# A change to a kernel

A Trainium2 kernel in Tile for eight cores. Each change is traced through the code before it is run; then its result is given, and at the end why.

## The inputs

From the reference program:

~~~python
kernel_name = 'mk_xattn_ffn_d1_seqx_r2_6e580a'
~~~

The reference program's inputs, by name, type and shape, before any split over the cores:

~~~text
x: bfloat16 [4, 2048, 512]
ctx_1024: bfloat16 [4, 154, 512]
L0_xattn_Wq: bfloat16 [512, 512]
L0_xattn_bq: bfloat16 [512]
L0_xattn_Wk: bfloat16 [512, 512]
L0_xattn_bk: bfloat16 [512]
L0_xattn_Wv: bfloat16 [512, 512]
L0_xattn_bv: bfloat16 [512]
L0_xattn_Wo: bfloat16 [512, 512]
L0_xattn_bo: bfloat16 [512]
L0_ffn_w1: bfloat16 [2048, 512]
L0_ffn_conv_w: bfloat16 [2048, 1, 3]
L0_ffn_conv_b: bfloat16 [2048]
L0_ffn_w2: bfloat16 [512, 2048]
~~~

## The kernel

This version passes the check below. Lines that stand in the diff are not repeated here, as marked.

~~~python
import numpy as np
import ml_dtypes
import concourse.bass as bass
import concourse.tile as tile
from concourse import mybir
from concourse.libnrt import PhysicalAddress, get_dma_mask_from_physical, logical_to_physical_core_id
BF = mybir.dt.bfloat16
F32 = mybir.dt.float32
I16 = mybir.dt.int16
ALU = mybir.AluOpType
ACTF = mybir.ActivationFunctionType
AX = mybir.AxisListType
PSUM = bass.MemoryType.PSUM
NT = 8
D = 512
H = 16
S = 154
HID = 2048
ISQ = 1.0 / float(np.sqrt(32.0))
GROUPS = [list(range(8))]
def input_shard_spec():
    b = ("core_a", "core_b")
    return {
        "x": (b, "hbm", None),
        "ctx_1024": (b, None, None),
        "L0_ffn_w1": (("core_a", "core_b", "hbm"), None),
        "L0_ffn_w2": (None, ("core_a", "core_b", "hbm")),
    }
def _tables():
    tab = np.zeros((8, 128, 128 + 160 + 64), np.float32)
    p = np.arange(128)[:, None]
# ... lines 32 to 49 stand in the diff
    Wq, Wk, Wv, Wo = (ins["L0_xattn_W" + c] for c in "qkvo")
    bq, bk, bv, bo = (ins["L0_xattn_b" + c] for c in "qkvo")
# ... lines 52 to 113 stand in the diff
    nc.scalar.activation(junk[:], w2_sb[:].rearrange("p a b -> p (a b)"), ACTF.Abs, accum_out=st_loc[:, 1:2])
    st_all = cst.tile([128, 8, 2], F32, name="st_all")
# ... lines 116 to 261 stand in the diff
                for u in range(2):
                    j = jj * 2 + u
                    sl = slice(32 * j, 32 * j + 32)
                    nc.tensor.matmul(sc[:, u, :], KT[sl, g, :], qT[sl, g, cs], start=True, stop=True)
                h0 = 4 * g + 2 * jj
                nc.scalar.activation(PM[:, h0:h0 + 2, :], sc[:], ACTF.Exp, scale=ISQ)
# ... lines 268 to 284 stand in the diff
                o = pv[:, g // 2, (g % 2) * 132:(g % 2) * 132 + 132]
                nc.tensor.matmul(o, PL[:, g, tk], VL[:, g, :, :].rearrange("p j d -> p (j d)"), start=True, stop=False)
                for j in range(4):
                    nc.tensor.matmul(o[:, j * 33:(j + 1) * 33], PM[:, 4 * g + j, tk], VA[:, 4 * g + j, :], start=False, stop=j == 3)
            rden = sm.tile([128, 2, 8, 1], F32, name="rden")
            an = att.tile([128, 2, 8, 32], BF, name="an", bufs=3)
            pvv = pv[:, :, 0:264].rearrange("p b (h e) -> p b h e", e=33)
# ... lines 292 to 337 stand in the diff
    edges = cst.tile([128, 8, 8], BF, name="edges")
    with tc.collective(replica_groups=GROUPS, shared_outs=[edges[:]], sems=1) as cc:
# ... lines 340 to 365 stand in the diff
            if m == 1:
                nc.vector.tensor_scalar(out=amx[:].rearrange("p a b -> p (a b)").bitcast(I32), in0=hv, scalar1=0x7FFF7FFF, scalar2=None, op0=ALU.bitwise_and)
            else:
                ab = ffn.tile([128, 2, 512], BF, name="ab")
                nc.vector.tensor_scalar(out=ab[:].rearrange("p a b -> p (a b)").bitcast(I32), in0=hv, scalar1=0x7FFF7FFF, scalar2=None, op0=ALU.bitwise_and)
                nc.vector.tensor_tensor(out=amx[:], in0=ab[:], in1=amx[:], op=ALU.max)
    def ffn_stats(c, amx):
# ... lines 373 to 379 stand in the diff
        r32 = sm.tile([128, 4], F32, name="r32")
        nc.vector.reciprocal(out=r32[:], in_=mx[:])
        sb = sm.tile([128, 4], BF, name="sb")
        nc.vector.tensor_copy(sb[:], r32[:])
        dq = ffn.tile([128, 4], F32, name="dq")
        nc.vector.tensor_copy(dq[:], sb[:])
        nc.vector.reciprocal(out=dq[:], in_=dq[:])
# ... lines 387 to 393 stand in the diff
    def quant(HS, sbc, m4, eng):
        qi = ffn.tile([128, 2, 512], I16, name="qi2", bufs=3)
        nc.vector.tensor_tensor(out=qi[:], in0=HS[:, m4 * 2:m4 * 2 + 2, :], in1=sbc[:].unsqueeze(1).to_broadcast([128, 2, 512]), op=ALU.mult)
        if eng is nc.scalar:
            nc.scalar.copy(HS[:, m4 * 2:m4 * 2 + 2, :], qi[:])
        else:
            eng.tensor_copy(HS[:, m4 * 2:m4 * 2 + 2, :], qi[:])
    ov = out.rearrange("b (h t p) d -> (b h) t p d", h=2, p=128)
# ... lines 402 to 408 stand in the diff
                if m == 15:
# ... lines 410 to 441 stand in the diff
        if m < 2:
            for q in range(4):
                quant(HS1, sbc1, m * 4 + q, nc.gpsimd)
        ffn1_tile(0, m, HS0, amx0)
        if m >= 3:
            for _ in range(5):
# ... lines 448 to 458 stand in the diff
~~~

## The check

Each version is built for the chip and then run in the instruction-level simulator with its race detector on. The run must end, and the outputs must be finite and agree with the reference within bounds. A version can fail by a data race, a semaphore race, a deadlock, NaN or inf, wrong values, a read of memory that it has not written, or a refusal by the build. The simulator fills memory that was never written with NaN and refuses most reads of bytes that still belong to an earlier tile. Tile gives a tile its slot at its first write; tiles of one tag take their slots in the order in which the code first writes them, while other ready work may be reordered; a deadlock over slots is found when the kernel is built. The race detector takes semaphore waits and drains, with what follows from them, as order. Queue order serves between TensorE's matmuls and transposes, except in the row-tile case below; on another engine it does not order a compute instruction's write after an earlier compute instruction's read, whatever the distance. It also counts as data races, when nothing orders them, two engines on one PSUM bank and 32-partition quadrant, reads included; two matmuls from different row tiles of one tiling mode into one bank and quadrant; and two Pool instructions in which different Q7 cores both read or both write the same 16 partitions, the cores being counted from each operand's start partition. A wait on an engine's compute instruction covers its earlier compute instructions. Most reads of SBUF or PSUM bytes last written under another tensor's name are refused, padding included.

## Change 1, to the kernel above

~~~diff
--- before.py
+++ after.py
@@ -32,18 +32,20 @@
     l = np.arange(128)[None, :]
     l2 = np.arange(160)[None, :]
     for r in range(8):
+        sel = np.zeros((8, 8), np.float32)
         if r % 2 == 0:
             tab[r, :, :128] = l >= p
             tab[r, :, 128:288] = l2 >= 128 + (p % 32)
-            sel = np.zeros((8, 8), np.float32)
             sel[r + 1, 0:4] = 1
         else:
             tab[r, :, :288] = 1
-            sel = np.zeros((8, 8), np.float32)
             sel[r - 1, 4:8] = 1
         tab[r, :, 288:] = sel.reshape(1, 64)
-    ident = np.eye(128, dtype=np.float32)
-    return tab.astype(ml_dtypes.bfloat16), ident.astype(ml_dtypes.bfloat16)
+    con = np.zeros((128, 128 + 128 + 4), np.float32)
+    con[:, :128] = np.eye(128)
+    con[:, 128:256] = (l // 32 == p // 32) & (l % 32 < 26)
+    con[:, 256:260] = (np.arange(4)[None, :] == p // 32) & (p % 32 < 26)
+    return tab.astype(ml_dtypes.bfloat16), con.astype(ml_dtypes.bfloat16)
 def kernel(tc, ins, outs):
     nc = tc.nc
     x, ctx = ins["x"], ins["ctx_1024"]
@@ -52,62 +54,157 @@
     w1, w2 = ins["L0_ffn_w1"], ins["L0_ffn_w2"]
     cwd, cbd = ins["L0_ffn_conv_w"], ins["L0_ffn_conv_b"]
     out = outs[0]
-    tabs, ident_np = _tables()
+    tabs, con_np = _tables()
     tab_d = nc.inline_tensor(tabs, "core_tables")
-    ident_d = nc.inline_tensor(ident_np, "ident_tab")
-    rowm_np = (np.arange(128) % 32 < 26).astype(np.float32).reshape(128, 1)
-    rowm_d = nc.inline_tensor(rowm_np, "rowm_tab")
-    pid = nc.sync.partition_id()
+    con_d = nc.inline_tensor(con_np, "con_tab")
     cst = tc.alloc_tile_pool(name="cst", bufs=1)
     wpool = tc.alloc_tile_pool(name="wts", bufs=1)
     sm = tc.alloc_tile_pool(name="sm", bufs=3)
     ps = tc.alloc_tile_pool(name="ps", bufs=2, space=PSUM)
     att = tc.alloc_tile_pool(name="att", bufs=1)
     pa = tc.alloc_tile_pool(name="pa", bufs=2, space=PSUM)
-    ident = cst.tile([128, 128], BF, name="ident")
-    nc.sync.dma_start(out=ident[:], in_=ident_d[:])
+    con = cst.tile([128, 260], BF, name="con")
+    ident = con[:, 0:128]
+    dmask = con[:, 128:256]
+    vmask = con[:, 256:260]
+    x_sb = cst.tile([128, NT, D], BF, name="x_sb")
+    xv = x[0].rearrange("(t p) d -> p t d", p=128)
     ctx_m = att.tile([128, D], BF, name="ctx_m")
     ctx_l = att.tile([26, D], BF, name="ctx_l")
-    nc.sync.dma_start(out=ctx_m[:], in_=ctx[0, 0:128, :])
-    nc.scalar.dma_start(out=ctx_l[:], in_=ctx[0, 128:154, :])
-    raw = {}
-    x_sb = cst.tile([128, NT, D], BF, name="x_sb")
-    xv = x[0].rearrange("(t p) d -> p t d", p=128)
-    nc.sync.dma_start(out=x_sb[:, 0:4, :], in_=xv[:, 0:4, :])
-    for n, W, e in (("q", Wq, nc.scalar), ("k", Wk, nc.sync), ("v", Wv, nc.scalar)):
-        raw[n] = att.tile([128, 4, D], BF, name="raw_" + n)
-        e.dma_start(out=raw[n][:], in_=W.rearrange("(t p) d -> p t d", p=128))
+    raw = {n: att.tile([128, 4, D], BF, name="raw_" + n) for n in "qkvo"}
+    Ws = {"q": Wq, "k": Wk, "v": Wv, "o": Wo}
+    def load_w(n, e):
+        e.dma_start(out=raw[n][:], in_=Ws[n].rearrange("(t p) d -> p t d", p=128))
     w1_sb = att.tile([128, 2, D], BF, name="w1_sb")
-    nc.gpsimd.dma_start(out=w1_sb[:], in_=w1.rearrange("(t p) d -> p t d", p=128))
     w2_sb = att.tile([128, 4, 256], BF, name="w2_sb")
-    nc.gpsimd.dma_start(out=w2_sb[:], in_=w2.rearrange("(t p) d -> p t d", p=128))
-    nc.sync.dma_start(out=x_sb[:, 4:8, :], in_=xv[:, 4:8, :])
-    raw["o"] = att.tile([128, 4, D], BF, name="raw_o")
-    nc.scalar.dma_start(out=raw["o"][:], in_=Wo.rearrange("(t p) d -> p t d", p=128))
+    bqk = cst.tile([128, 2, 4], BF, name="bqk")
+    bvr = cst.tile([1, D], BF, name="bvr")
+    bob = cst.tile([128, D], BF, name="bob")
+    cwb = cst.tile([128, 16, 4], BF, name="cwb")
     tab = cst.tile([128, 352], BF, name="tab")
-    nc.sync.dma_start(out=tab[:], in_=tab_d[bass.ds(pid, 1), :, :].rearrange("o p w -> p (o w)"))
-    rowm = cst.tile([128, 1], F32, name="rowm")
-    nc.sync.dma_start(out=rowm[:], in_=rowm_d[:])
-    bqk = cst.tile([128, 2, 4], BF, name="bqk")
+    nc.sync.dma_start(out=x_sb[:, 0:2, :], in_=xv[:, 0:2, :])
+    nc.scalar.dma_start(out=con[:], in_=con_d[:])
+    nc.scalar.dma_start(out=ctx_m[:], in_=ctx[0, 0:128, :])
     with nc.allow_non_contiguous_dma("small"):
         nc.gpsimd.dma_start(out=bqk[:, 0, :], in_=bq.rearrange("(g p) -> p g", p=128))
         nc.gpsimd.dma_start(out=bqk[:, 1, :], in_=bk.rearrange("(g p) -> p g", p=128))
-    bvr = cst.tile([1, D], BF, name="bvr")
+    load_w("q", nc.sync)
+    nc.scalar.dma_start(out=ctx_l[:], in_=ctx[0, 128:154, :])
+    nc.sync.dma_start(out=x_sb[:, 2:4, :], in_=xv[:, 2:4, :])
+    load_w("k", nc.scalar)
+    load_w("v", nc.sync)
     nc.gpsimd.dma_start(out=bvr[:], in_=bv[None, :])
-    bob = cst.tile([128, D], BF, name="bob")
+    nc.gpsimd.dma_start(out=w1_sb[:], in_=w1.rearrange("(t p) d -> p t d", p=128))
+    nc.gpsimd.dma_start(out=w2_sb[:], in_=w2.rearrange("(t p) d -> p t d", p=128))
+    nc.sync.dma_start(out=x_sb[:, 4:8, :], in_=xv[:, 4:8, :])
+    load_w("o", nc.scalar)
     nc.gpsimd.dma_start(out=bob[:], in_=bo[None, :].to_broadcast([128, D]))
-    cwb = cst.tile([128, 16, 4], BF, name="cwb")
+    pid = nc.sync.partition_id()
+    nc.sync.dma_start(out=tab[:], in_=tab_d[bass.ds(pid, 1), :, :].rearrange("o p w -> p (o w)"))
     with nc.allow_non_contiguous_dma("small"):
         nc.sync.dma_start(out=cwb[:, :, 0:3], in_=cwd.rearrange("(m p) o j -> p m (o j)", p=128))
         nc.sync.dma_start(out=cwb[:, :, 3:4], in_=cbd.rearrange("(m p o) -> p m o", p=128, o=1))
-    bqk32 = cst.tile([128, 2, 4], F32, name="bqk32")
-    nc.vector.tensor_copy(bqk32[:], bqk[:])
     ones_r = cst.tile([1, 128], BF, name="ones_r")
     nc.vector.memset(ones_r[:], 1.0)
     ones_sq = cst.tile([128, 128], F32, name="ones_sq")
     nc.vector.memset(ones_sq[:], 1.0)
     mhalf = cst.tile([128, 4], F32, name="mhalf")
     nc.vector.memset(mhalf[:], -0.5)
+    ctxT = att.tile([128, 4, 160], BF, name="ctxT")
+    nc.vector.memset(ctxT[:], 0.0)
+    WT = {}
+    def transpose_w(n):
+        WT[n] = att.tile([128, 4, D], BF, name="WT_" + n)
+        tp = pa.tile([128, 4, D], BF, name="sc")
+        for k in range(4):
+            for ot in range(4):
+                nc.tensor.transpose(tp[:, k, ot * 128:(ot + 1) * 128], raw[n][:, ot, k * 128:(k + 1) * 128], ident)
+        nc.scalar.copy(WT[n][:, 0:2, :], tp[:, 0:2, :])
+        nc.scalar.copy(WT[n][:, 2:4, :], tp[:, 2:4, :])
+    xnT = att.tile([128, 4, 1024], BF, name="xnT")
+    x_res = cst.tile([128, NT, D], F32, name="x_res")
+    qT = att.tile([128, 4, 1024], BF, name="qT")
+    def rstd2(dst, var):
+        ve = sm.tile([128, 2], F32, name="ve")
+        nc.gpsimd.tensor_scalar(out=ve[:], in0=var, scalar1=1e-5, scalar2=None, op0=ALU.add)
+        nc.gpsimd.tensor_tensor(out=dst, in0=ve[:], in1=mhalf[:, 0:2], op=ALU.pow)
+    def ln1(h):
+        mv = sm.tile([128, 2, 2], F32, name="mv1")
+        for u in range(2):
+            st = sm.tile([128, 6], F32, name="bst")
+            nc.vector.bn_stats(out=st[:], in_=x_sb[:, 2 * h + u, :])
+            nc.vector.bn_aggr(out=mv[:, u, :], in_=st[:])
+        rs = sm.tile([128, 2], F32, name="rs1")
+        rstd2(rs[:], mv[:, :, 1])
+        tp = ps.tile([128, 4, 256], BF, name="tp", tag="mm")
+        for u in range(2):
+            xn = att.tile([128, D], BF, name="xn", bufs=4)
+            nc.vector.tensor_scalar(out=xn[:], in0=x_sb[:, 2 * h + u, :], scalar1=mv[:, u, 0:1], scalar2=rs[:, u:u + 1], op0=ALU.subtract, op1=ALU.mult)
+            for k in range(4):
+                nc.tensor.transpose(tp[:, k, u * 128:(u + 1) * 128], xn[:, k * 128:(k + 1) * 128], ident)
+        nc.vector.tensor_copy(xnT[:, :, h * 256:(h + 1) * 256], tp[:])
+    def qproj(c):
+        for g in range(4):
+            mm = ps.tile([128, D], F32, name="mm", tag="mm")
+            for k in range(4):
+                nc.tensor.matmul(mm[:], WT["q"][:, k, g * 128:(g + 1) * 128], xnT[:, k, c * 512:(c + 1) * 512], start=k == 0, stop=k == 3)
+            if g % 2 == 0:
+                nc.scalar.activation(qT[:, g, c * 512:(c + 1) * 512], mm[:], ACTF.Identity, bias=bqk32[:, 0, g:g + 1])
+            else:
+                nc.vector.tensor_scalar(out=qT[:, g, c * 512:(c + 1) * 512], in0=mm[:], scalar1=bqk32[:, 0, g:g + 1], scalar2=None, op0=ALU.add)
+    ln1(0)
+    bqk32 = cst.tile([128, 2, 4], F32, name="bqk32")
+    nc.gpsimd.tensor_copy(bqk32[:], bqk[:])
+    transpose_w("q")
+    ln1(1)
+    tp = ps.tile([128, D], BF, name="tp", tag="mm")
+    for k in range(4):
+        nc.tensor.transpose(tp[:, k * 128:(k + 1) * 128], ctx_m[:, k * 128:(k + 1) * 128], ident)
+    nc.scalar.copy(ctxT[:, :, 0:128], tp[:].rearrange("p (k s) -> p k s", k=4))
+    tp = ps.tile([128, D], BF, name="tp", tag="mm")
+    for k in range(4):
+        nc.tensor.transpose(tp[:, k * 128:k * 128 + 26], ctx_l[:, k * 128:(k + 1) * 128], con[0:26, 0:26])
+    nc.vector.tensor_copy(ctxT[:, :, 128:154], tp[:].rearrange("p (k s) -> p k s", k=4)[:, :, 0:26])
+    ctxTL = att.tile([128, 4, 4, 32], BF, name="ctxTL")
+    nc.gpsimd.tensor_copy(ctxTL[:], ctxT[:, :, 128:160].unsqueeze(2).to_broadcast([128, 4, 4, 32]))
+    transpose_w("k")
+    qproj(0)
+    KT = att.tile([128, 4, 128], BF, name="KT")
+    KL = att.tile([128, 4, 4, 32], BF, name="KL")
+    mk = pa.tile([128, 2, 512], F32, name="pv", bufs=1)
+    for g in range(4):
+        for k in range(4):
+            nc.tensor.matmul(mk[:, 0, g * 128:(g + 1) * 128], WT["k"][:, k, g * 128:(g + 1) * 128], ctxT[:, k, 0:128], start=k == 0, stop=k == 3)
+    for g in range(4):
+        for k in range(4):
+            nc.tensor.matmul(mk[:, 1, g * 32:(g + 1) * 32], WT["k"][:, k, g * 128:(g + 1) * 128], ctxT[:, k, 128:160], start=k == 0, stop=k == 3)
+    nc.vector.tensor_tensor(out=KT[:], in0=mk[:, 0, :].rearrange("p (g s) -> p g s", g=4), in1=bqk32[:, 1, :].unsqueeze(2).to_broadcast([128, 4, 128]), op=ALU.add)
+    kl = att.tile([128, 4, 32], BF, name="kl")
+    nc.vector.tensor_tensor(out=kl[:], in0=mk[:, 1, 0:128].rearrange("p (g s) -> p g s", g=4), in1=bqk32[:, 1, :].unsqueeze(2).to_broadcast([128, 4, 32]), op=ALU.add)
+    nc.vector.tensor_tensor(out=KL[:], in0=kl[:].unsqueeze(2).to_broadcast([128, 4, 4, 32]),
+                            in1=dmask.rearrange("p (j s) -> p j s", j=4).unsqueeze(1).to_broadcast([128, 4, 4, 32]), op=ALU.mult)
+    transpose_w("v")
+    VA = att.tile([128, 16, 33], BF, name="VA")
+    nc.gpsimd.memset(VA[:, :, 32:33], 1.0)
+    mm = ps.tile([128, D], F32, name="mm", tag="mm")
+    for k in range(4):
+        nc.tensor.matmul(mm[:], ctxT[:, k, 0:128], WT["v"][:, k, :], start=k == 0, stop=False)
+    nc.tensor.matmul(mm[:], ones_r[:], bvr[:], start=False, stop=True)
+    nc.scalar.copy(VA[:, :, 0:32], mm[:].rearrange("p (h d) -> p h d", h=16))
+    VL = att.tile([128, 4, 4, 33], BF, name="VL")
+    vm16 = att.tile([128, 16], BF, name="vm16")
+    nc.gpsimd.tensor_copy(vm16[:].rearrange("p (g j) -> p g j", g=4), vmask.unsqueeze(1).to_broadcast([128, 4, 4]))
+    nc.gpsimd.tensor_copy(VL[:, :, :, 32], vmask.unsqueeze(1).to_broadcast([128, 4, 4]))
+    mm = ps.tile([128, D], F32, name="mm", tag="mm")
+    for k in range(4):
+        nc.tensor.matmul(mm[:], ctxTL[:, k, :, :], WT["v"][:, k, :], start=k == 0, stop=False)
+    nc.tensor.matmul(mm[:], ones_r[:], bvr[:], start=False, stop=True)
+    nc.vector.tensor_tensor(out=VL[:, :, :, 0:32].rearrange("p g j d -> p (g j) d"), in0=mm[:].rearrange("p (h d) -> p h d", h=16),
+                            in1=vm16[:].unsqueeze(2).to_broadcast([128, 16, 32]), op=ALU.mult)
+    ln1(2)
+    ln1(3)
+    qproj(1)
+    transpose_w("o")
     st_loc = cst.tile([128, 2], F32, name="st_loc")
     junk = att.tile([128, 1024], BF, name="junk")
     nc.scalar.activation(junk[:], w1_sb[:].rearrange("p a b -> p (a b)"), ACTF.Abs, accum_out=st_loc[:, 0:1])
@@ -116,146 +213,51 @@
     with tc.collective(replica_groups=GROUPS, shared_outs=[st_all[:]], sems=1) as cc:
         inc = cc.remote_dma_broadcast_einops(st_all[:], st_loc[:], remote_sem=cc.sems[0], repeat="R p f -> S p R f")
         cc.wait_inc(cc.sems[0], inc, acquire=[st_all[:]])
+    mean_ps = ps.tile([128, D], F32, name="mm", tag="mm")
+    nc.tensor.matmul(mean_ps[:, 0:16], ones_sq[:], st_all[:].rearrange("p r f -> p (r f)"), start=True, stop=True)
     st_sum = cst.tile([128, 2], F32, name="st_sum")
-    nc.vector.tensor_reduce(out=st_sum[:], in_=st_all[:].rearrange("p r f -> p f r"), axis=AX.X, op=ALU.add)
-    mean_ps = ps.tile([128, D], F32, name="mm", tag="mm")
-    nc.tensor.matmul(mean_ps[:, 0:2], ones_sq[:], st_sum[:], start=True, stop=True)
+    nc.vector.tensor_reduce(out=st_sum[:], in_=mean_ps[:, 0:16].rearrange("p (r f) -> p f r", f=2), axis=AX.X, op=ALU.add)
     means = cst.tile([128, 2], F32, name="means")
-    nc.vector.tensor_scalar(out=means[:], in0=mean_ps[:, 0:2], scalar1=1.0 / (512 * 2048), scalar2=1e-5, op0=ALU.mult, op1=ALU.max)
+    nc.gpsimd.tensor_scalar(out=means[:], in0=st_sum[:], scalar1=1.0 / (512 * 2048), scalar2=1e-5, op0=ALU.mult, op1=ALU.max)
     thr = cst.tile([128, 2, 2], F32, name="thr")
-    nc.vector.tensor_scalar(out=thr[:, 0, :], in0=means[:], scalar1=0.5, scalar2=None, op0=ALU.mult)
-    nc.vector.tensor_scalar(out=thr[:, 1, :], in0=means[:], scalar1=-0.5, scalar2=None, op0=ALU.mult)
-    cw = cst.tile([128, 16, 4], F32, name="cw")
-    nc.vector.tensor_scalar(out=cw[:, :, 0:3], in0=cwb[:, :, 0:3], scalar1=means[:, 0:1], scalar2=None, op0=ALU.mult)
-    nc.vector.tensor_copy(cw[:, :, 3:4], cwb[:, :, 3:4])
-    dq2 = cst.tile([128, 1], F32, name="dq2")
-    nc.vector.tensor_scalar(out=dq2[:], in0=means[:, 1:2], scalar1=1.0, scalar2=None, op0=ALU.mult)
+    nc.gpsimd.tensor_scalar(out=thr[:, 0, :], in0=means[:], scalar1=0.5, scalar2=None, op0=ALU.mult)
+    nc.gpsimd.tensor_scalar(out=thr[:, 1, :], in0=means[:], scalar1=-0.5, scalar2=None, op0=ALU.mult)
     wq_loc = att.tile([128, 2, 1024], BF, name="wq_loc")
     for i, src in ((0, w1_sb), (1, w2_sb)):
         sv = src[:].rearrange("p a b -> p (a b)")
         neg = att.tile([128, 1024], BF, name="neg", tag="neg")
-        nc.vector.tensor_scalar(out=neg[:], in0=sv, scalar1=thr[:, 1, i:i + 1], scalar2=None, op0=ALU.is_lt)
-        nc.vector.scalar_tensor_tensor(out=wq_loc[:, i, :], in0=sv, scalar=thr[:, 0, i:i + 1], in1=neg[:], op0=ALU.is_gt, op1=ALU.subtract)
+        nc.gpsimd.tensor_scalar(out=neg[:], in0=sv, scalar1=thr[:, 1, i:i + 1], scalar2=None, op0=ALU.is_lt)
+        nc.gpsimd.tensor_scalar(out=wq_loc[:, i, :], in0=sv, scalar1=thr[:, 0, i:i + 1], scalar2=None, op0=ALU.is_gt)
+        nc.gpsimd.tensor_tensor(out=wq_loc[:, i, :], in0=wq_loc[:, i, :], in1=neg[:], op=ALU.subtract)
     wT_loc = att.tile([128, 2048], BF, name="wT_loc")
-    for k2 in range(2):
-        tp = ps.tile([128, D], BF, name="tp", tag="mm")
-        for kk in range(2):
-            for i in range(2):
-                k = k2 * 2 + kk
-                nc.tensor.transpose(tp[:, kk * 256 + i * 128: kk * 256 + i * 128 + 128],
-                                    wq_loc[:, 0, i * 512 + k * 128: i * 512 + k * 128 + 128], ident[:])
-        nc.any.tensor_copy(wT_loc[:, k2 * 512:(k2 + 1) * 512], tp[:])
+    tp = pa.tile([128, 2048], BF, name="sc")
+    for k in range(4):
+        for i in range(2):
+            nc.tensor.transpose(tp[:, k * 256 + i * 128: k * 256 + i * 128 + 128], wq_loc[:, 0, i * 512 + k * 128: i * 512 + k * 128 + 128], ident)
+    nc.scalar.copy(wT_loc[:, 0:1024], tp[:, 0:1024])
     for i in range(2):
-        tp = ps.tile([128, D], BF, name="tp", tag="mm")
         for t in range(4):
-            nc.tensor.transpose(tp[:, t * 128:(t + 1) * 128],
-                                wq_loc[:, 1, t * 256 + i * 128: t * 256 + i * 128 + 128], ident[:])
-        nc.any.tensor_copy(wT_loc[:, 1024 + i * 512: 1024 + (i + 1) * 512], tp[:])
+            nc.tensor.transpose(tp[:, 1024 + i * 512 + t * 128: 1024 + i * 512 + (t + 1) * 128], wq_loc[:, 1, t * 256 + i * 128: t * 256 + i * 128 + 128], ident)
+    nc.scalar.copy(wT_loc[:, 1024:2048], tp[:, 1024:2048])
     w_all = wpool.tile([128, 8, 2048], BF, name="w_all")
     with tc.collective(replica_groups=GROUPS, shared_outs=[w_all[:]], sems=1) as cc:
         inc = cc.remote_dma_broadcast_einops(w_all[:], wT_loc[:], remote_sem=cc.sems[0], repeat="R p f -> S p R f")
         cc.wait_inc(cc.sems[0], inc, acquire=[w_all[:]])
+    cw = cst.tile([128, 16, 4], F32, name="cw")
+    nc.gpsimd.tensor_scalar(out=cw[:, :, 0:3], in0=cwb[:, :, 0:3], scalar1=means[:, 0:1], scalar2=None, op0=ALU.mult)
+    nc.gpsimd.tensor_copy(cw[:, :, 3:4], cwb[:, :, 3:4])
+    dq2 = means[:, 1:2]
     def w1T(m, k):
         r, i = divmod(m, 2)
         return w_all[:, r, k * 256 + i * 128: k * 256 + i * 128 + 128]
     def w2T(m):
         r, i = divmod(m, 2)
         return w_all[:, r, 1024 + i * 512: 1024 + (i + 1) * 512]
-    ctxT = att.tile([128, 4, 160], BF, name="ctxT")
-    nc.vector.memset(ctxT[:], 0.0)
-    tp = ps.tile([128, D], BF, name="tp", tag="mm")
-    for k in range(4):
-        nc.tensor.transpose(tp[:, k * 128:(k + 1) * 128], ctx_m[:, k * 128:(k + 1) * 128], ident[:])
-    nc.vector.tensor_copy(ctxT[:, :, 0:128], tp[:].rearrange("p (k s) -> p k s", k=4))
-    tp = ps.tile([128, D], BF, name="tp", tag="mm")
-    for k in range(4):
-        nc.tensor.transpose(tp[:, k * 128:k * 128 + 26], ctx_l[:, k * 128:(k + 1) * 128], ident[0:26, 0:26])
-    nc.vector.tensor_copy(ctxT[:, :, 128:154], tp[:].rearrange("p (k s) -> p k s", k=4)[:, :, 0:26])
-    ctxTL = att.tile([128, 4, 4, 32], BF, name="ctxTL")
-    for j in range(4):
-        nc.vector.tensor_copy(ctxTL[:, :, j, :], ctxT[:, :, 128:160])
-    WT = {}
-    def transpose_w(n):
-        WT[n] = att.tile([128, 4, D], BF, name="WT_" + n)
-        for k in range(4):
-            tp = ps.tile([128, D], BF, name="tp", tag="mm")
-            for ot in range(4):
-                nc.tensor.transpose(tp[:, ot * 128:(ot + 1) * 128], raw[n][:, ot, k * 128:(k + 1) * 128], ident[:])
-            nc.any.tensor_copy(WT[n][:, k, :], tp[:])
-    xnT = att.tile([128, 4, 1024], BF, name="xnT")
-    x_res = cst.tile([128, NT, D], F32, name="x_res")
-    qT = att.tile([128, 4, 1024], BF, name="qT")
-    def rstd4(dst, var):
-        ve = sm.tile([128, 4], F32, name="ve")
-        nc.gpsimd.tensor_scalar(out=ve[:], in0=var, scalar1=1e-5, scalar2=None, op0=ALU.add)
-        nc.gpsimd.tensor_tensor(out=dst, in0=ve[:], in1=mhalf[:], op=ALU.pow)
-    def ln1(c):
-        mv = sm.tile([128, 4, 2], F32, name="mv1")
-        for t4 in range(4):
-            st = sm.tile([128, 6], F32, name="bst")
-            nc.vector.bn_stats(out=st[:], in_=x_sb[:, c * 4 + t4, :])
-            nc.vector.bn_aggr(out=mv[:, t4, :], in_=st[:])
-        rs = sm.tile([128, 4], F32, name="rs1")
-        rstd4(rs[:], mv[:, :, 1])
-        for t4 in range(4):
-            t = c * 4 + t4
-            xn = att.tile([128, D], BF, name="xn", bufs=3)
-            nc.vector.tensor_scalar(out=xn[:], in0=x_sb[:, t, :], scalar1=mv[:, t4, 0:1], scalar2=rs[:, t4:t4 + 1], op0=ALU.subtract, op1=ALU.mult)
-            tp = ps.tile([128, D], BF, name="tp", tag="mm")
-            for k in range(4):
-                nc.tensor.transpose(tp[:, k * 128:(k + 1) * 128], xn[:, k * 128:(k + 1) * 128], ident[:])
-            nc.any.tensor_copy(xnT[:, :, t * 128:(t + 1) * 128], tp[:].rearrange("p (k s) -> p k s", k=4))
-    def qproj(c):
-        for g in range(4):
-            mm = ps.tile([128, D], F32, name="mm", tag="mm")
-            for k in range(4):
-                nc.tensor.matmul(mm[:], WT["q"][:, k, g * 128:(g + 1) * 128], xnT[:, k, c * 512:(c + 1) * 512], start=k == 0, stop=k == 3)
-            nc.vector.tensor_scalar(out=qT[:, g, c * 512:(c + 1) * 512], in0=mm[:], scalar1=bqk32[:, 0, g:g + 1], scalar2=None, op0=ALU.add)
-    ln1(0)
-    transpose_w("q")
-    transpose_w("k")
-    KT = att.tile([128, 4, 128], BF, name="KT")
-    KL = att.tile([128, 4, 128], BF, name="KL")
-    nc.vector.memset(KL[:], 0.0)
-    for g in range(4):
-        mm = ps.tile([128, D], F32, name="mm", tag="mm")
-        for k in range(4):
-            nc.tensor.matmul(mm[:, 0:160], WT["k"][:, k, g * 128:(g + 1) * 128], ctxT[:, k, :], start=k == 0, stop=k == 3)
-        nc.vector.tensor_scalar(out=KT[:, g, :], in0=mm[:, 0:128], scalar1=bqk32[:, 1, g:g + 1], scalar2=None, op0=ALU.add)
-        for j in range(4):
-            sl = slice(32 * j, 32 * j + 32)
-            nc.vector.tensor_scalar(out=KL[sl, g, 32 * j:32 * j + 26], in0=mm[sl, 128:154], scalar1=bqk32[sl, 1, g:g + 1], scalar2=None, op0=ALU.add)
-    transpose_w("v")
-    VA = att.tile([128, 16, 33], BF, name="VA")
-    nc.vector.memset(VA[:, :, 32:33], 1.0)
-    mm = ps.tile([128, D], F32, name="mm", tag="mm")
-    for k in range(4):
-        nc.tensor.matmul(mm[:], ctxT[:, k, 0:128], WT["v"][:, k, :], start=k == 0, stop=False)
-    nc.tensor.matmul(mm[:], ones_r[:], bvr[:], start=False, stop=True)
-    nc.vector.tensor_copy(VA[:, :, 0:32], mm[:].rearrange("p (h d) -> p h d", h=16))
-    VL = att.tile([128, 4, 4, 33], BF, name="VL")
-    nc.vector.memset(VL[:], 0.0)
-    mm = ps.tile([128, D], F32, name="mm", tag="mm")
-    for k in range(4):
-        nc.tensor.matmul(mm[:], ctxTL[:, k, :, :], WT["v"][:, k, :], start=k == 0, stop=False)
-    nc.tensor.matmul(mm[:], ones_r[:], bvr[:], start=False, stop=True)
-    mv4 = mm[:].rearrange("p (g j d) -> p g j d", g=4, j=4)
-    for j in range(4):
-        sl = slice(32 * j, 32 * j + 32)
-        nc.vector.tensor_scalar(out=VL[sl, :, j, 0:32], in0=mv4[sl, :, j, :], scalar1=rowm[sl, :], scalar2=None, op0=ALU.mult)
-        for g in range(4):
-            nc.vector.tensor_copy(VL[sl, g, j, 32:33], rowm[sl, :])
-    qproj(0)
-    ln1(1)
-    qproj(1)
-    transpose_w("o")
-    for t in range(NT):
-        nc.gpsimd.tensor_tensor(out=x_res[:, t, :], in0=x_sb[:, t, :], in1=bob[:], op=ALU.add)
     xhT = cst.tile([128, 4, 1026], BF, name="xhT")
-    def attention(c):
+    def scores(c):
         cs = slice(c * 512, (c + 1) * 512)
-        PM = att.tile([128, 16, 512], BF, name="PM", tag="PM")
-        PL = att.tile([128, 4, 512], BF, name="PL", tag="PL")
+        PM = att.tile([128, 16, 512], BF, name="PM", tag="PM", bufs=2)
+        PL = att.tile([128, 4, 512], BF, name="PL", tag="PL", bufs=2)
         for g in range(4):
             for jj in range(2):
                 sc = pa.tile([128, 2, 512], F32, name="sc")
@@ -268,17 +270,19 @@
             if g % 2 == 1:
                 sc = pa.tile([128, 2, 512], F32, name="sc")
                 for u in range(2):
-                    nc.tensor.matmul(sc[:, u, :], KL[:, g - 1 + u, :], qT[:, g - 1 + u, cs], start=True, stop=True)
+                    nc.tensor.matmul(sc[:, u, :], KL[:, g - 1 + u, :, :].rearrange("p j s -> p (j s)"), qT[:, g - 1 + u, cs], start=True, stop=True)
                 nc.scalar.activation(PL[:, g - 1:g + 1, :], sc[:], ACTF.Exp, scale=ISQ)
-        if c == 0:
-            for g in range(4):
+            if c == 0:
                 nc.vector.tensor_tensor(out=PM[:, 4 * g:4 * g + 4, 0:128], in0=PM[:, 4 * g:4 * g + 4, 0:128],
                                         in1=tab[:, 0:128].unsqueeze(1).to_broadcast([128, 4, 128]), op=ALU.mult)
+        if c == 0:
             nc.vector.tensor_tensor(out=PL[:, :, 0:160], in0=PL[:, :, 0:160],
                                     in1=tab[:, 128:288].unsqueeze(1).to_broadcast([128, 4, 160]), op=ALU.mult)
-        mv = sm.tile([128, 4, 2], F32, name="mv2")
-        for t4 in range(4):
-            t = c * 4 + t4
+        return PM, PL
+    def ctx_out(c, h, PM, PL):
+        tp = ps.tile([128, 2, D], BF, name="tp", tag="mm")
+        for u in range(2):
+            t4 = 2 * h + u
             tk = slice(t4 * 128, (t4 + 1) * 128)
             pv = pa.tile([128, 2, 512], F32, name="pv", bufs=1)
             for g in range(4):
@@ -292,46 +296,53 @@
             nc.vector.reciprocal(out=rden[:], in_=pvv[:, :, :, 32:33])
             for b2 in range(2):
                 nc.vector.tensor_tensor(out=an[:, b2], in0=pvv[:, b2, :, 0:32], in1=rden[:, b2].to_broadcast([128, 8, 32]), op=ALU.mult)
-            tp = ps.tile([128, D], BF, name="tp", tag="mm")
             anf = an[:].rearrange("p a b c -> p (a b c)")
             for k in range(4):
-                nc.tensor.transpose(tp[:, k * 128:(k + 1) * 128], anf[:, k * 128:(k + 1) * 128], ident[:])
-            aT = att.tile([128, D], BF, name="aT", bufs=3)
-            nc.any.tensor_copy(aT[:], tp[:])
+                nc.tensor.transpose(tp[:, u, k * 128:(k + 1) * 128], anf[:, k * 128:(k + 1) * 128], ident)
+        aT = att.tile([128, 2, D], BF, name="aT", bufs=2)
+        nc.scalar.copy(aT[:], tp[:])
+        mv = sm.tile([128, 2, 2], F32, name="mv2")
+        dd = att.tile([128, 2, D], F32, name="dd", bufs=2)
+        nm = sm.tile([128, 2], F32, name="nm")
+        am = sm.tile([128, 2], F32, name="am")
+        for u in range(2):
+            t = c * 4 + 2 * h + u
             mm = ps.tile([128, D], F32, name="mm", tag="mm")
             for k in range(4):
-                nc.tensor.matmul(mm[:], aT[:, k * 128:(k + 1) * 128], WT["o"][:, k, :], start=k == 0, stop=k == 3)
+                nc.tensor.matmul(mm[:], aT[:, u, k * 128:(k + 1) * 128], WT["o"][:, k, :], start=k == 0, stop=k == 3)
             nc.vector.tensor_tensor(out=x_res[:, t, :], in0=mm[:], in1=x_res[:, t, :], op=ALU.add)
             st = sm.tile([128, 6], F32, name="bst")
             nc.vector.bn_stats(out=st[:], in_=x_res[:, t, :])
-            nc.vector.bn_aggr(out=mv[:, t4, :], in_=st[:])
-        rs = sm.tile([128, 4], F32, name="rs2")
-        rstd4(rs[:], mv[:, :, 1])
-        am = sm.tile([128, 4], F32, name="am")
-        ds = []
-        for t4 in range(4):
-            t = c * 4 + t4
-            dd = att.tile([128, D], F32, name="dd", bufs=4)
-            nc.vector.tensor_scalar(out=dd[:], in0=x_res[:, t, :], scalar1=mv[:, t4, 0:1], scalar2=rs[:, t4:t4 + 1], op0=ALU.subtract, op1=ALU.mult)
-            nc.vector.tensor_reduce(out=am[:, t4:t4 + 1], in_=dd[:], axis=AX.X, op=ALU.max, apply_absolute_value=True)
-            ds.append(dd)
-        nc.vector.tensor_scalar(out=am[:], in0=am[:], scalar1=1e-5, scalar2=None, op0=ALU.max)
-        inv = sm.tile([128, 4], F32, name="inv")
-        nc.vector.tensor_scalar(out=inv[:], in0=am[:], scalar1=1.0 / 127.0, scalar2=None, op0=ALU.mult)
-        scl = sm.tile([128, 4], F32, name="scl")
+            nc.vector.bn_aggr(out=mv[:, u, :], in_=st[:])
+            nc.vector.tensor_scalar(out=nm[:, u:u + 1], in0=mv[:, u, 0:1], scalar1=-1.0, scalar2=None, op0=ALU.mult)
+            nc.scalar.activation(dd[:, u, :], x_res[:, t, :], ACTF.Identity, bias=nm[:, u:u + 1])
+            nc.vector.tensor_reduce(out=am[:, u:u + 1], in_=dd[:, u, :], axis=AX.X, op=ALU.max, apply_absolute_value=True)
+        rs = sm.tile([128, 2], F32, name="rs2")
+        rstd2(rs[:], mv[:, :, 1])
+        inv = sm.tile([128, 2], F32, name="inv")
+        nc.vector.tensor_tensor(out=inv[:], in0=am[:], in1=rs[:], op=ALU.mult)
+        nc.vector.tensor_scalar(out=inv[:], in0=inv[:], scalar1=1e-5, scalar2=1.0 / 127.0, op0=ALU.max, op1=ALU.mult)
+        scl = sm.tile([128, 2], F32, name="scl")
         nc.vector.reciprocal(out=scl[:], in_=inv[:])
-        for t4 in range(4):
-            t = c * 4 + t4
+        nc.vector.tensor_tensor(out=scl[:], in0=scl[:], in1=rs[:], op=ALU.mult)
+        tp = ps.tile([128, 4, 256], BF, name="tp", tag="mm")
+        for u in range(2):
             qi = att.tile([128, D], I16, name="qi", bufs=3)
-            nc.vector.tensor_scalar(out=qi[:], in0=ds[t4][:], scalar1=scl[:, t4:t4 + 1], scalar2=None, op0=ALU.mult)
+            nc.scalar.activation(qi[:], dd[:, u, :], ACTF.Identity, scale=scl[:, u:u + 1])
             xh = att.tile([128, D], BF, name="xh", bufs=3)
-            nc.vector.tensor_scalar(out=xh[:], in0=qi[:], scalar1=inv[:, t4:t4 + 1], scalar2=None, op0=ALU.mult)
-            tp = ps.tile([128, D], BF, name="tp", tag="mm")
+            nc.gpsimd.tensor_scalar(out=xh[:], in0=qi[:], scalar1=inv[:, u:u + 1], scalar2=None, op0=ALU.mult)
             for k in range(4):
-                nc.tensor.transpose(tp[:, k * 128:(k + 1) * 128], xh[:, k * 128:(k + 1) * 128], ident[:])
-            nc.any.tensor_copy(xhT[:, :, 1 + t * 128:1 + (t + 1) * 128], tp[:].rearrange("p (k s) -> p k s", k=4))
-    attention(0)
-    attention(1)
+                nc.tensor.transpose(tp[:, k, u * 128:(u + 1) * 128], xh[:, k * 128:(k + 1) * 128], ident)
+        t0 = c * 512 + h * 256
+        nc.vector.tensor_copy(xhT[:, :, 1 + t0:1 + t0 + 256], tp[:])
+    for t in range(NT):
+        nc.gpsimd.tensor_tensor(out=x_res[:, t, :], in0=x_sb[:, t, :], in1=bob[:], op=ALU.add)
+    P0 = scores(0)
+    ctx_out(0, 0, *P0)
+    ctx_out(0, 1, *P0)
+    P1 = scores(1)
+    ctx_out(1, 0, *P1)
+    ctx_out(1, 1, *P1)
     edge = cst.tile([128, 8], BF, name="edge")
     nc.vector.tensor_copy(edge[:, 0:4], xhT[:, :, 1])
     nc.vector.tensor_copy(edge[:, 4:8], xhT[:, :, 1024])
@@ -340,26 +351,28 @@
         inc = cc.remote_dma_broadcast_einops(edges[:], edge[:], remote_sem=cc.sems[0], repeat="R p f -> S p R f")
         cc.wait_inc(cc.sems[0], inc, acquire=[edges[:]])
     em = cst.tile([128, 64], F32, name="em")
-    nc.vector.tensor_tensor(out=em[:], in0=edges[:].rearrange("p r f -> p (r f)"), in1=tab[:, 288:352], op=ALU.mult)
     halo = cst.tile([128, 8], F32, name="halo")
-    nc.vector.tensor_reduce(out=halo[:], in_=em[:].rearrange("p (r f) -> p f r", r=8), axis=AX.X, op=ALU.add)
-    nc.vector.tensor_copy(xhT[:, :, 1025], halo[:, 0:4])
-    nc.vector.tensor_copy(xhT[:, :, 0], halo[:, 4:8])
+    def put_halo():
+        nc.gpsimd.tensor_tensor(out=em[:], in0=edges[:].rearrange("p r f -> p (r f)"), in1=tab[:, 288:352], op=ALU.mult)
+        nc.vector.tensor_reduce(out=halo[:], in_=em[:].rearrange("p (r f) -> p f r", r=8), axis=AX.X, op=ALU.add)
+        nc.gpsimd.tensor_copy(xhT[:, :, 1025], halo[:, 0:4])
+        nc.gpsimd.tensor_copy(xhT[:, :, 0], halo[:, 4:8])
     pa.release()
     att.release()
     ffn = tc.alloc_tile_pool(name="ffn", bufs=2)
     ph = tc.alloc_tile_pool(name="ph", bufs=3, space=PSUM)
+    PIECES = ((768, 0), (256, 512))
+    TILES = ((6, 7, 0, 1), (2, 3, 4, 5))
     def ffn1_tile(c, m, HS, amx):
-        hp = ph.tile([128, 1024], F32, name="hp")
+        hp = ph.tile([128, 2, 512], F32, name="hp")
         for k in range(4):
-            nc.tensor.matmul(hp[:, 0:512], w1T(m, k), xhT[:, k, c * 512:c * 512 + 512], start=k == 0, stop=k == 3)
-        for k in range(4):
-            nc.tensor.matmul(hp[:, 512:514], w1T(m, k), xhT[:, k, c * 512 + 512:c * 512 + 514], start=k == 0, stop=k == 3)
-        t0 = ffn.tile([128, 512], F32, name="t0", bufs=3)
-        nc.scalar.activation(t0[:], hp[:, 1:513], ACTF.Identity, scale=cw[:, m, 1:2], bias=cw[:, m, 3:4])
-        nc.vector.scalar_tensor_tensor(out=t0[:], in0=hp[:, 0:512], scalar=cw[:, m, 0:1], in1=t0[:], op0=ALU.mult, op1=ALU.add)
-        nc.vector.scalar_tensor_tensor(out=t0[:], in0=hp[:, 2:514], scalar=cw[:, m, 2:3], in1=t0[:], op0=ALU.mult, op1=ALU.add)
-        nc.scalar.activation(HS[:, m, :], t0[:], ACTF.Silu)
+            for b2 in range(2):
+                nc.tensor.matmul(hp[:, b2, 0:258], w1T(m, k), xhT[:, k, PIECES[c][b2]:PIECES[c][b2] + 258], start=k == 0, stop=k == 3)
+        t0 = ffn.tile([128, 2, 256], F32, name="t0", bufs=3)
+        nc.scalar.activation(t0[:], hp[:, :, 1:257], ACTF.Identity, scale=cw[:, m, 1:2], bias=cw[:, m, 3:4])
+        nc.vector.scalar_tensor_tensor(out=t0[:], in0=hp[:, :, 0:256], scalar=cw[:, m, 0:1], in1=t0[:], op0=ALU.mult, op1=ALU.add)
+        nc.vector.scalar_tensor_tensor(out=t0[:], in0=hp[:, :, 2:258], scalar=cw[:, m, 2:3], in1=t0[:], op0=ALU.mult, op1=ALU.add)
+        nc.scalar.activation(HS[:, m, :], t0[:].rearrange("p b s -> p (b s)"), ACTF.Silu)
         if m % 2 == 1:
             I32 = mybir.dt.int32
             hv = HS[:, m - 1:m + 1, :].rearrange("p a b -> p (a b)").bitcast(I32)
@@ -373,7 +386,7 @@
         nc.vector.tensor_tensor(out=amx[:, 0, :], in0=amx[:, 0, :], in1=amx[:, 1, :], op=ALU.max)
         tp = ps.tile([128, D], BF, name="tp", tag="mm")
         for t4 in range(4):
-            nc.tensor.transpose(tp[:, t4 * 128:(t4 + 1) * 128], amx[:, 0, t4 * 128:(t4 + 1) * 128], ident[:])
+            nc.tensor.transpose(tp[:, t4 * 128:(t4 + 1) * 128], amx[:, 0, t4 * 128:(t4 + 1) * 128], ident)
         mx = sm.tile([128, 4], F32, name="mx")
         nc.vector.tensor_reduce(out=mx[:], in_=tp[:].rearrange("p (t s) -> p t s", t=4), axis=AX.X, op=ALU.max)
         nc.vector.tensor_scalar(out=mx[:], in0=mx[:], scalar1=1e-5, scalar2=1.0 / 127.0, op0=ALU.max, op1=ALU.mult)
@@ -387,7 +400,7 @@
         nc.vector.tensor_scalar(out=dq[:], in0=dq[:], scalar1=dq2[:], scalar2=None, op0=ALU.mult)
         bc = ps.tile([128, D], F32, name="mm", tag="mm")
         for t4 in range(4):
-            nc.tensor.matmul(bc[:, t4 * 128:(t4 + 1) * 128], sb[:, t4:t4 + 1].to_broadcast([128, 128]), ident[:], start=True, stop=True)
+            nc.tensor.matmul(bc[:, t4 * 128:(t4 + 1) * 128], sb[:, t4:t4 + 1].to_broadcast([128, 128]), ident, start=True, stop=True)
         sbc = ffn.tile([128, 512], BF, name="sbc")
         nc.scalar.copy(sbc[:], bc[:])
         return sbc, dq
@@ -402,7 +415,7 @@
     ot = ffn.tile([128, 8, 512], BF, name="ot", bufs=1)
     def ffn2_steps(c, HS, dq):
         for t4 in range(4):
-            t = c * 4 + t4
+            t = TILES[c][t4]
             acc = ps.tile([128, D], F32, name="mm", tag="mm")
             for m in range(16):
                 nc.tensor.matmul(acc[:], HS[:, m, t4 * 128:(t4 + 1) * 128], w2T(m), start=m == 0, stop=m == 15)
@@ -410,32 +423,33 @@
                     nc.vector.scalar_tensor_tensor(out=ot[:, t, :], in0=acc[:], scalar=dq[:, t4:t4 + 1], in1=x_res[:, t, :], op0=ALU.mult, op1=ALU.add)
                     nc.sync.dma_start(out=ov[0, t], in_=ot[:, t, :])
                 yield
-    def gather():
-        ld = nc.dram_tensor("land", [8, 8, 128, 512], BF)
-        order = [4, 5, 6, 7, 0, 1, 2, 3]
-        with tc.collective(replica_groups=GROUPS, shared_outs=[ld[:]], sems=9) as cc:
-            passed = cc.remote_sem_update_broadcast(cc.sems[8]).ins
-            for arm in tc.SwitchCoreId([mybir.EngineType.Pool]):
+    def gather(c):
+        ld = nc.dram_tensor("land%d" % c, [4, 8, 128, 512], BF)
+        with tc.collective(replica_groups=GROUPS, shared_outs=[ld[:]], sems=5) as cc:
+            passed = cc.remote_sem_update_broadcast(cc.sems[4]).ins
+            for arm in tc.SwitchCoreId([mybir.EngineType.Pool, mybir.EngineType.SP]):
                 rank = arm.logical % 8
                 base = arm.logical - rank
                 phys = [logical_to_physical_core_id(base + r, arm.node_id_4, trn_type="TRN2") for r in range(8)]
                 if rank == 0:
                     inc = sum(bin(get_dma_mask_from_physical(p, phys[0])).count("1") for p in phys[1:])
-                    for i, t in enumerate(order):
-                        cc.wait_inc(cc.sems[i], inc, acquire=[ld[t]])
-                        nc.gpsimd.dma_start(out=ov[1:8, t], in_=ld[t, 1:8])
+                    for i, t in enumerate(TILES[c]):
+                        cc.wait_inc(cc.sems[i], inc, acquire=[ld[i]])
+                        nc.sync.dma_start(out=ov[1:8, t], in_=ld[i, 1:8])
                 else:
                     dst = PhysicalAddress.from_phys(phys[0], node_id=arm.node_id_4)
-                    for i, t in enumerate(order):
-                        cc.remote_dma(ld[t, rank], ot[:, t, :], remote_sem=cc.sems[i], pid=dst.pnc,
+                    for i, t in enumerate(TILES[c]):
+                        cc.remote_dma(ld[i, rank], ot[:, t, :], remote_sem=cc.sems[i], pid=dst.pnc,
                                       routing_id=dst.rid, dma_engine_mask=get_dma_mask_from_physical(phys[rank], phys[0]))
-            cc.wait_inc(cc.sems[8], passed.remote_sem_inc(), acquire=[ld[:]])
+            cc.wait_inc(cc.sems[4], passed.remote_sem_inc(), acquire=[ld[:]])
     HS1 = ffn.tile([128, 16, 512], BF, name="HS")
     HS0 = ffn.tile([128, 16, 512], BF, name="HS")
     amx1 = ffn.tile([128, 2, 512], BF, name="amx")
     amx0 = ffn.tile([128, 2, 512], BF, name="amx")
     for m in range(16):
         ffn1_tile(1, m, HS1, amx1)
+        if m == 7:
+            put_halo()
     sbc1, dq1 = ffn_stats(1, amx1)
     g2 = ffn2_steps(1, HS1, dq1)
     for m in range(16):
@@ -448,11 +462,12 @@
                 next(g2, None)
     for _ in g2:
         pass
+    gather(1)
     sbc0, dq0 = ffn_stats(0, amx0)
     for q in range(8):
         quant(HS0, sbc0, q, (nc.gpsimd, nc.scalar, nc.vector)[q % 3])
     for _ in ffn2_steps(0, HS0, dq0):
         pass
-    gather()
+    gather(0)
     for p in (ph, ffn, ps, sm, wpool, cst):
         p.release()
~~~

### Trace

1. Hunks in order.
   - `_tables`: `con` [128,260] replaces `ident` and `rowm`.
   - Loads: reordered; `xn` gets bufs=4.
   - `transpose_w` uses `pa` tag `sc`. `ln1` works on pairs of token tiles with `rstd2`. `mk` uses tag `pv`. KL and VL are built by masks.
   - Stats: the matmul now precedes the reduce. Ternarising moves to Pool. `dq2` becomes a view of `means`.
   - Attention: split into `scores` and `ctx_out`. PM, PL, `aT` and `dd` get bufs=2, and `dd` and `aT` hold two token tiles.
   - Halo: deferred into `put_halo`.
   - `ffn1_tile`: two 258-column pieces. `TILES` reorders the tokens.
   - `gather(c)`: called twice, five semaphores each, over Pool and SP.

2. `con` slices. `dmask[p,l]` is 1 for l//32 == p//32 and l%32 < 26. `vmask[p,j]` is 1 for j == p//32 and p%32 < 26. At p=33, KL keeps j=1, s=0..25, as the removed `KL[sl, g, 32*j:32*j+26]` did. `kl` reads `ctxT` columns 128..159. Columns 154..159 come from the memset, so no NaN meets the mask.

3. VL: is every byte written before `PL @ VL`? Pool writes `VL[:, :, :, 32]` and Vector writes 0:32 for all 16 (g,j) pairs. `vm16[p,g,j]` equals `vmask[p,j]`. The view `(g j)` has steps 132 = 4*33, so it folds. Every byte is covered.

4. PSUM banks. `ps` tag `mm`: [128,4,256] BF is 2048 B, one bank, times 2. `sc`: [128,4,512] BF, [128,2048] BF and [128,2,512] F32 are each 4096 B, two banks, times 2. `pv` takes two. The sum is 2+4+2 = 8. This takes the tag from the given name, as `name="sc"` suggests. Later `hp` takes 3*2 banks beside `ps`: 8 again.

5. Accumulation groups. In `mk` bank 0, g=0 finishes k=3 before g=1 issues its start, so a cleared bit harms no open sum. In `ffn1_tile`, b2=0 and b2=1 interleave over k, but `hp[:, 0]` and `hp[:, 1]` are separate 2 KiB banks. The Trainium skill's page on PSUM limits a start's clear to one bank, so both groups stay intact.

6. Slots of tag `mm` in `ctx_out`: `tp` takes one and is freed after `aT`. Then come `mm` u=0 and u=1, then the second `tp`. `pv` bufs=1: the u=1 write waits for the `an` products of u=0, which need no later tile. No cycle results.

7. FFN indices. c=1 reads `xhT` 256..513 and 512..769, giving tokens 256..767, which are `TILES[1]` = 2,3,4,5. c=0 reads 768..1025 and 0..257, giving tiles 6,7,0,1. Only c=0 needs columns 0 and 1025, and `put_halo` writes them at m=7 of c=1. Values and order agree.

8. Scaling. `inv` = max(am*rs, 1e-5)/127 and `scl` = rs/inv, while `dd` is x minus the mean. The product is the earlier normalised value over `inv`, within 127, so it fits I16. `xh` = qi*inv is unchanged in meaning.

9. Statistics. Summing partitions first and ranks afterwards gives the same sum. Pool reads `st_sum` in SBUF, never PSUM. `wT_loc` offsets k*256+i*128 and 1024+i*512+t*128 match `w1T` and `w2T`.

10. SBUF: does the growth fit? PM and PL doubling adds 20 KiB, so the total needs bytes, with slots rounded to 32 B.
   - `att`: raw and WT 32768; `xnT`, `qT` 16384; PM 32768; PL 8192; `dd` 2*4096 = 8192; `xn`, `aT`, `wq_loc`, `wT_loc` 16384; `an`, `qi`, `xh` 9216; `w1_sb`, `w2_sb`, `junk`, `neg` 8192; `ctx_m`, `ctx_l`, `ctxTL`, KT, KL 5120; `ctxT` 1280; `kl` 256; VA and VL 2112; `vm16` 32. Sum 140896.
   - `wts`: 8*2048*2 = 32768.
   - `cst`: `x_sb` 8192, `x_res` 16384, `xhT` 8208 rounded to 8224, `con` 520 rounded to 544, `bvr` and `bob` 2048, `cwb` 128, `tab` 704, `ones_r` 256, `ones_sq` 512, `st_all` 64, `cw` 256, `edges` 128, `em` 256, nine small tiles 288. Sum 37984.
   - `sm`, bufs=3: thirteen tags of 32 B give 1248, `rden` gives 192. Sum 1440.
   - Total: 140896 + 32768 + 37984 + 1440 = 213088.

11. The Trainium skill's SBUF page gives 224 KiB less 16 KiB of descriptor scratch, 212992 B. The total is 96 B above it. `cst`, `wts` and `sm` are still open while `att` lives, so all four coexist. `mx`, `r32` and `sb` (288 B) are written only after `att` is released; if their slots were not counted, 212800 would fit. A pool under a live one needs its full extent fixed, so they are counted. The earlier kernel had one PM and one PL and stood well below.

12. `gather(c)`: `land1` and `land0` are separate, with indices 0..3 and semaphores 0..3 plus 4. Rank 0 waits for `ld[i]` with `acquire`, then SP issues the copy, and SP is in the switch list. The printed lines do not show which engine carries the wait, so this remains a smaller doubt.

13. Forecast: data flow, banks and indices hold in the steps above. The space sum exceeds the limit by 96 B with padding and full pool extents, which the build would meet before any run. The margin is thin, so a pass remains quite possible. In that case the riskiest access is SP's read of `ld[i]`, closed by `cc.wait_inc(cc.sems[i], inc, acquire=[ld[i]])`.

Verdict before the run: the build refuses it (chance of passing: 46 in 100).

### Result

The version was refused by the build.

~~~text
ValueError: Not enough space for pool "att" with 137.59375 kb per partition, max_allocated=0 in MemoryType.SB. There was 137.34375 kb per partition left
Pool allocated at kernel.py:74
~~~

## Trying a fix

Steps 10 and 11 found it. "att" needs 137.59375 kb, exactly step 10's 140896 B; 137.34375 kb (140640 B) is left. The lack is 256 B, not 96. A repair must free that; the fourth `xn` slot, added by the change, costs 1024 B and holds no needed value.

~~~diff
--- before.py
+++ after.py
@@ -139,5 +139,5 @@
         tp = ps.tile([128, 4, 256], BF, name="tp", tag="mm")
         for u in range(2):
-            xn = att.tile([128, D], BF, name="xn", bufs=4)
+            xn = att.tile([128, D], BF, name="xn", bufs=3)
             nc.vector.tensor_scalar(out=xn[:], in0=x_sb[:, 2 * h + u, :], scalar1=mv[:, u, 0:1], scalar2=rs[:, u:u + 1], op0=ALU.subtract, op1=ALU.mult)
             for k in range(4):
~~~

With three `xn` slots `att` takes 139872 B of 140640 B, leaving 768 B. Each `xn` is freed by its own four transposes, which need no later `xn`, so no slot cycle arises. The `ffn` pool replaces `att` and is far smaller. The remaining risk is a second fault hidden by the refusal, most likely in the two `gather` collectives over Pool and SP or in numeric agreement. Chance of passing: 66 in 100.

The patched version passed the check.

The run confirms that the freed 1024 B suffice and that no second fault stops the check; the patched version was not run on a chip. The patch cures the fault: the pool really needs less memory. It gives up the fourth `xn` buffer of the change, so a fourth `xn` waits for the transposes of the first. Giving `junk` the tag of `neg` would free 2048 B instead, though no run tested that.

## Why change 1 failed

Pools that are open together must fit one partition together, each at its full extent: every tag counts its largest tile times its `bufs`, whenever its tiles are written. The 224 KiB less the descriptor scratch come from the Trainium skill's page on SBUF. The change makes "att" 22816 B larger: 20480 B for the second `PM` and the second `PL`, 1024 B each for `xn` and `aT`, 256 B for `kl` and 32 B for `vm16`. The doubling is the largest part, but the pool is over by only 256 B, so taking back one of the smaller parts of at least that size is enough.

On a chip. The build refuses this version, so no program exists and nothing reaches a chip.

The trace in hindsight. The forecast was right, and steps 10 and 11 decided it. Step 11 is false in "The total is 96 B above it", and step 13 repeats the figure: the shortage is 256 B. Step 10's total of 213088, held against step 11's 212992 B, misses the shortage by 160 B. The 160 B are taken outside "att", beyond what step 10 adds up for the other pools; their source is not printed. The result settles the doubt about `mx`, `r32` and `sb` only in part: without their 288 B the pool would have fitted by 32 B, so counting them likely mattered. Step 12 left the wait's engine open. By default `cc.wait_inc` executes nothing and holds no engine; this core's later accesses of `ld[i]` wait for the count, which covers the SP copy. The patched version passed with these lines unchanged.

To carry over. When a change raises `bufs` on large tiles in a pool that lives beside others, add the pools up in bytes with padding, and treat a total within a few hundred bytes below the limit as undecided, since the builder may take bytes that the printed tiles do not show.
